# A change to a kernel

A Trainium2 kernel in raw Bass. Each change is traced through the code before it is run; then its result is given, and at the end why.

## The inputs

From the reference program:

~~~python
kernel_name = 'mk_perceiver_d1_seqx_r8_638a38'
~~~

The reference program's inputs, by name, type and shape:

~~~text
x: float32 [128, 32, 256]
ctx_1024: float32 [128, 257, 128]
L0_xattn_Wq: float32 [256, 2048]
L0_xattn_Wk: float32 [128, 2048]
L0_xattn_Wv: float32 [128, 2048]
L0_xattn_Wo: float32 [2048, 256]
L0_xattn_gq: float32 [128]
L0_xattn_gk: float32 [128]
L0_attn_mu_x: float32 [256]
L0_attn_Wx1: float32 [256, 160]
L0_attn_Wx2: float32 [5, 32, 256]
L0_attn_Wr: float32 [256, 128]
L0_attn_Ww1: float32 [256, 64]
L0_attn_Ww2: float32 [64, 128]
L0_attn_bw: float32 [128]
L0_attn_Wk: float32 [256, 128]
L0_attn_Wv: float32 [256, 256]
L0_attn_Wg: float32 [256, 256]
L0_attn_bonus: float32 [32, 4]
L0_attn_gn_w: float32 [8]
L0_attn_gn_b: float32 [8]
L0_attn_Wo: float32 [256, 256]
L0_ffn_w_gate: float32 [1024, 256]
L0_ffn_w_up: float32 [1024, 256]
L0_ffn_w_down: float32 [256, 1024]
~~~

## The kernel

This version passes the check below. Parts that the changes do not touch are left out, as marked.

~~~python
from contextlib import ExitStack
import concourse.bass as bass
from concourse import mybir
F32=mybir.dt.float32; F32R=mybir.dt.float32r; BF16=mybir.dt.bfloat16; I32=mybir.dt.int32
ACT=mybir.ActivationFunctionType; ALU=mybir.AluOpType; AX=mybir.AxisListType
P=128
MAGIC = 12582912.0
EPS = 1e-5
def new_semaphore(nc, held, name):
    held.append(nc.alloc_semaphore(name))
    return held[-1]
def ge(eng, sem, val):
    if isinstance(val, int) and val <= 0: return
    eng.wait_ge(sem, val)
def wait_apart(eng, mark, const, *waits):
    for sem, val in waits:
# ... lines 17 to 26 left out
def key_norms(nc, held, ctx_dram, wk_dram, rk_dram, wq_dram, wv_dram, wo_dram, wq, wk, wv, wo):
    B, SKV, C = ctx_dram.shape
    N = wk_dram.shape[1]
    H = N // P
    GROUPS = B // 4
    HALF = 4 * P
    CH = N // 2
    with ExitStack() as st:
        sb = lambda n, s, d: st.enter_context(nc.sbuf_tensor(n, s, d))
        pb = lambda n, s, d: st.enter_context(nc.psum_tensor(n, s, d))
        sem = lambda n: new_semaphore(nc, held, n)
        ident = sb("kn_ident", [P, P], F32)
# ... lines 39 to 59 left out
        keys = [pb(f"kn_keys{i}", [P, CH], F32) for i in range(3)]
# ... lines 61 to 216 left out
        def _(act):
# ... lines 218 to 223 left out
            def split_rows(m, j, loads):
                s, half = (j // 2) % 2, j % 2
# ... lines 226 to 285 left out
        def _(dve):
# ... lines 287 to 294 left out
            def double_rows(m, j):
                s, half = (j // 2) % 2, j % 2
# ... lines 297 to 308 left out
            def sums(m, j, n):
                kind, k, c = UNITS[n]
                if n == 0 and j % 2 == 0:
                    before = m // 2 - 1 if isinstance(m, int) else sums_g[0]
# ... lines 313 to 322 left out
                col = sums_column(j, k, c)
# ... lines 324 to 368 left out
        def _(pool):
# ... lines 370 to 385 left out
            def inverse_root(g, s, sums, width=8 * H):
# ... lines 387 to 412 left out
PER = 8
def query_norms(nc, held, x_dram, wq, wq_hi, wq_lo, xT_dram, rq_dram):
    B, SQ, DIM = x_dram.shape
    N = wq_hi.shape[2]
    H = N // P
# ... lines 418 to 420 left out
    with ExitStack() as st:
        def sb(n, s, d=F32): return st.enter_context(nc.sbuf_tensor("qn_" + n, s, d))
        def pb(n): return st.enter_context(nc.psum_tensor("qn_" + n, [P, 512], F32))
        def sem(n): return new_semaphore(nc, held, "qn_" + n)
        ident, mhalf = sb("ident", [P, P]), sb("mhalf", [P, H])
        x = [sb(f"x{n}", [P, DIM]) for n in range(4)]
        stats, mv = [sb(f"stats{n}", [P, 6]) for n in range(2)], [sb(f"mv{n}", [P, 2]) for n in range(4)]
        varx, rstd, shift = ([sb(f"{w}{n}", [P, 1]) for n in range(4)] for w in ("varx", "rstd", "shift"))
# ... lines 429 to 437 left out
        ident_ready, const_ready = sem("ident_ready"), sem("const_ready")
# ... lines 439 to 464 left out
        def _(pe):
            def columns(t):
                pe.wait_ge(xln_ready, t + 1)
                ge(pe, xlo_ready, t - 1)
                for a in range(2):
                    mm = pe.transpose(b_col[t % 2][:, a * P:(a + 1) * P], xln[t % 2][:, a * P:(a + 1) * P], ident[:, :])
                mm.then_inc(x_turned, 1)
# ... lines 472 to 567 left out
        def _(pool):
# ... lines 569 to 579 left out
            def inverse_root(t):
                pool.wait_ge(qss_ready, PARTS * (t + 1))
                ge(pool, rq_ready, 2 * t)
                pool.tensor_scalar(ms[:, :], qss[t % 2][:, :], 1.0 / P, 1e-5, ALU.mult, ALU.add).then_inc(rq_ready, 1)
                pool.wait_ge(rq_ready, 2 * t + 1)
                pool.tensor_tensor(rq[:, t, :], ms[:, :], mhalf[:, :], ALU.pow).then_inc(rq_ready, 1)
# ... lines 586 to 596 left out
def cross_attention(nc, held, x_dram, ctx_dram, wq, wk, wv, wo, qk_hi, qk_lo, vo_hi, vo_lo, gq_dram, gk_dram, rk_dram, xT_dram, rq_dram, vs_dram, ps_dram, x1_dram, weights, ident):
    B, SQ, DIM = x_dram.shape
    SKV, C = ctx_dram.shape[1:]
    N = wk.shape[1]
    H = N // P
    SBS = B // PER
    TOK = PER * SQ
# ... lines 604 to 608 left out
    with ExitStack() as st:
        def sb(n, s, d, stack=st): return stack.enter_context(nc.sbuf_tensor("ca_" + n, s, d))
        def pb(n, s, d, stack=st): return stack.enter_context(nc.psum_tensor("ca_" + n, s, d))
        def sem(n): return new_semaphore(nc, held, "ca_" + n)
# ... lines 613 to 709 left out
        xT = [sb(f"xT{n}", [P, 2, 2, TOK], F32R) for n in range(2)]
# ... lines 711 to 732 left out
        const_ready, diag_ready = sem("const_ready"), sem("diag_ready")
# ... lines 734 to 750 left out
        def live(b, n=B):
            return not isinstance(b, int) or 0 <= b < n
# ... lines 753 to 776 left out
        def u_pair(w, odd, n):
            half = slice(n % 2 * 2 * SQ, (n % 2 + 1) * 2 * SQ)
# ... lines 779 to 1022 left out
        def _(dve):
# ... lines 1024 to 1106 left out
            for k in range(H // 2):
                dve.wait_ge(vshi_ready, k + 1)
                ge(dve, vs_stored[k % 2], 32 * (k // 2))
                dve.tensor_tensor(pT_lo[:, k % 2, :], b_p[k % 2][:, :], pT_hi[:, k % 2, :].bitcast(F32), ALU.subtract).then_inc(vslo_ready, 1)
# ... lines 1111 to 1115 left out
        def _(pool):
            const = ident[0:1, 1:2]
            def split_rows(b, bb):
# ... lines 1119 to 1122 left out
                pool.tensor_tensor(row_lo[n][:, :, :], rows[n][:, :, :], row_hi[n][:, :, :].bitcast(F32), ALU.subtract).then_inc(split_ready, 1)
# ... lines 1124 to 1144 left out
            pool.wait_ge(const_ready, 4)
            last_key(0, 0)
            run(pool, slot)
def time_mixing(nc, held, x1_dram, mu_dram, wx1_dram, wx2_dram, wr_dram, ww1_dram, ww2_dram, bw_dram, wk_dram, wv_dram,
                wg_dram, bonus_dram, gw_dram, gb_dram, wo_dram, x2_dram, ff_dram, ff_cols, ff_scale):
    B, SQ, DIM = x1_dram.shape
    NMIX, RLO = wx2_dram.shape[0:2]
    NH, HQK = bonus_dram.shape
    DK, DV, GLO = wr_dram.shape[1], wv_dram.shape[1], ww1_dram.shape[1]
    HV = gw_dram.shape[0]
    F = ff_dram[0].shape[0]
    ST = HQK * HV
    T = 4
    GROUPS = SQ // T
    TOK = T * B
    ORDER = [1, 0, 2, 3, 4]
    with ExitStack() as st:
        def sb(n, s, d=F32): return st.enter_context(nc.sbuf_tensor("tm_" + n, s, d))
        def pb(n, w=512): return st.enter_context(nc.psum_tensor("tm_" + n, [P, w], F32))
        def sem(n): return new_semaphore(nc, held, "tm_" + n)
        ident = sb("ident", [P, P])
        wx1 = sb("wx1", [P, 2, NMIX * RLO])
        wx2, wx2l = sb("wx2", [P, DIM]), sb("wx2l", [RLO, DIM])
        wr, wk, wv, wg = sb("wr", [P, 2, DK]), sb("wk", [P, 2, DK]), sb("wv", [P, 2, DV]), sb("wg", [P, 2, DV])
        ww1, ww2 = sb("ww1", [P, 2, GLO]), sb("ww2", [GLO + 1, DK])
        wo = sb("wo", [P, 2, DIM])
        identb, ones = sb("identb", [P, P], BF16), sb("ones", [P, P])
        part, scale, inv = sb("part", [P, 6]), sb("scale", [P, 3]), sb("inv", [P, 3])
        mu, bonus = sb("mu", [P, 2]), sb("bonus", [P, DK])
# ... lines 1174 to 1176 left out
        junk, xn = sb("junk", [P, T, DIM]), sb("xn", [P, T, DIM])
        total, nmean, ssq, rstd, shiftn = (sb(w, [P, T]) for w in ("total", "nmean", "ssq", "rstd", "shiftn"))
        varx = sb("varx", [P, T])
        xT = [sb(f"xT{n}", [P, 2, B + TOK]) for n in range(2)]
        dT, xp = [sb(f"dT{n}", [P, 2, TOK]) for n in range(2)], sb("xp", [P, 2, TOK])
        z, zl = sb("z", [P, TOK]), sb("zl", [RLO, TOK])
        xm = [sb(f"xm{n}", [P, 2, TOK]) for n in range(NMIX)]
        hT = sb("hT", [GLO + 1, TOK])
# ... lines 1185 to 1187 left out
        sgT = [sb(f"sgT{n}", [P, 2, TOK]) for n in range(2)]
        prod = [sb(f"prod{n}", [P, NH, HV, HQK + 1]) for n in range(T)]
# ... lines 1190 to 1192 left out
        osq = sb("osq", [P, T * DV])
        var, std, ors = (sb(w, [P, T * NH]) for w in ("var", "std", "ors"))
# ... lines 1195 to 1206 stand in the diff
        ident_ready, const_ready = sem("ident_ready"), sem("const_ready")
        xg_loaded, xr_loaded, x2_stored = ([sem(f"{w}{n}") for n in range(2)] for w in ("xg_loaded", "xr_loaded", "x2_stored"))
        sum_ready, nmean_ready, ssq_ready, norm_ready, xn_ready = (sem(n) for n in ("sum_ready", "nmean_ready", "ssq_ready", "norm_ready", "xn_ready"))
        turned, xT_ready, tail_ready, dT_ready, xp_ready = (sem(n) for n in ("turned", "xT_ready", "tail_ready", "dT_ready", "xp_ready"))
        z_filled, z_ready, mix_filled, mix_ready, xm_ready = (sem(n) for n in ("z_filled", "z_ready", "mix_filled", "mix_ready", "xm_ready"))
        h_filled, h_ready = sem("h_filled"), sem("h_ready")
        r_filled, r_taken, k_filled, k_taken, v_filled, v_taken, dec_filled, dec_taken, g_filled, sg_ready = \
            (sem(n) for n in ("r_filled", "r_taken", "k_filled", "k_taken", "v_filled", "v_taken", "dec_filled", "dec_taken", "g_filled", "sg_ready"))
        dec_ready, kv_ready, rku_ready, own_ready, ownv_ready, scan = \
            (sem(n) for n in ("dec_ready", "kv_ready", "rku_ready", "own_ready", "ownv_ready", "scan"))
        osq_ready, var_ready, std_ready, ors_ready, on_ready = (sem(n) for n in ("osq_ready", "var_ready", "std_ready", "ors_ready", "on_ready"))
# ... lines 1218 to 1228 stand in the diff
            def load(j):
# ... lines 1230 to 1239 stand in the diff
                    sp.dma_start(raw[2 * n + h].rearrange("p (r n) -> p r n", r=4),
                                 ff_dram[n].rearrange("(h r p) n -> h p r n", h=2, p=P)[h]).then_inc(raw_loaded[n], 16)
            for h in range(2):
                sp.dma_start(raw[4 + h], ff_dram[2][h * P:(h + 1) * P, :]).then_inc(raw_loaded[2], 16)
            for w, d in ((wr, wr_dram), (wk, wk_dram), (wg, wg_dram), (ww1, ww1_dram), (wo, wo_dram)):
                sp.dma_start(w[:, :, :], d.rearrange("(a p) n -> p a n", p=P)).then_inc(w_loaded, 16)
            sp.dma_start(wx2[:, :], wx2_dram[0:4, :, :].rearrange("n r d -> (n r) d")).then_inc(w_loaded, 16)
            sp.dma_start(wx2l[:, :], wx2_dram[4, :, :]).then_inc(w_loaded, 16)
            sp.dma_start(ww2[0:GLO, :], ww2_dram).then_inc(w_loaded, 16)
            sp.dma_start(ww2[GLO:GLO + 1, :], bw_dram.rearrange("(a n) -> a n", a=1)).then_inc(w_loaded, 16)
            sp.dma_start(bonus[:, :], bonus_dram.rearrange("(a h) k -> a (h k)", a=1).broadcast_to((P, DK))).then_inc(w_loaded, 16)
# ... lines 1251 to 1257 stand in the diff
                sp.dma_start(x2_dram[:, T * j:T * (j + 1), :], x2[n][:, :, :]).then_inc(x2_stored[n], 16)
            load(2)
            load(3)
            load(4)
            for h in range(P // HV):
                for w, d in ((gw, gw_dram), (gb, gb_dram)):
                    sp.dma_start(w[h * HV:(h + 1) * HV, :], d.rearrange("(v a) -> v a", a=1)).then_inc(affine_loaded, 16)
            for j in range(GROUPS):
                if j + 5 < GROUPS:
                    load(j + 5)
                store(j)
            for n in range(2):
                sp.wait_ge(x2_stored[n], 16 * (GROUPS // 2))
        @block.tensor
        def _(pe):
# ... lines 1273 to 1288 stand in the diff
                    mm.then_inc(z_filled, 1)
            def mixing(j, q):
# ... lines 1291 to 1307 stand in the diff
            def hidden(j):
                pe.wait_ge(xm_ready, NM * j + 2)
# ... lines 1310 to 1318 left out
            def receptance(j):
                pe.wait_ge(xm_ready, NM * j + 4)
                freed(j, 1)
                tokens(b_a[1], xm[0], wr).then_inc(r_filled, 1)
            def decay(j):
                pe.wait_ge(h_ready, j + 1)
                for t in range(T):
                    mm = pe.matmul(b_a[0][:, t * DK:(t + 1) * DK], hT[:, t * P:(t + 1) * P], ww2[:, :], start=True, stop=True)
                mm.then_inc(dec_filled, 1)
            def keys(j):
                pe.wait_ge(xm_ready, NM * j + 6)
                pe.wait_ge(r_taken, j + 1)
                tokens(b_a[1], xm[2], wk).then_inc(k_filled, 1)
            def values(j):
                pe.wait_ge(xm_ready, NM * j + 8)
                for half in range(2):
                    pe.wait_ge(k_taken if half else dec_taken, j + 1)
                    for t in range(2):
                        s = slice((2 * half + t) * P, (2 * half + t + 1) * P)
                        for a in range(2):
                            mm = pe.matmul(b_a[half][:, t * DV:(t + 1) * DV], xm[3][:, a, s], wv[:, a, :], start=(a == 0), stop=(a == 1))
                    mm.then_inc(v_filled, 1)
            def gates(j):
# ... lines 1342 to 1347 stand in the diff
            def weight_sums():
# ... lines 1349 to 1371 stand in the diff
                    mm.then_inc(o_turned, 1)
            def output(j):
                pe.wait_ge(oT_ready, 2 * (j + 1))
                for t in range(T):
                    for a in range(2):
                        mm = pe.matmul(b_o[t // 2][:, (t % 2) * DIM:(t % 2 + 1) * DIM], oT[:, a, t * P:(t + 1) * P], wo[:, a, :],
                                       start=(a == 0), stop=(a == 1))
# ... lines 1379 to 1424 stand in the diff
            def sums(j):
                n = j % 2
                act.wait_ge(xg_loaded[n], 16 * (j // 2 + 1))
                ge(act, nmean_ready, j)
                for t in range(T):
                    s = act.activation(junk[:, t, :], xg[n][:, t, :], ACT.Copy, accum_out=total[:, t:t + 1])
# ... lines 1431 to 1438 left out
            def normalise(j):
# ... lines 1440 to 1442 left out
                for t in range(T):
                    s = act.activation(xn[:, t, :], xg[n][:, t, :], ACT.Identity, bias=shiftn[:, t:t + 1], scale=rstd[:, t:t + 1])
                s.then_inc(xn_ready, 1)
            def columns(j):
                n = j % 2
                ge(act, xm_ready, NM * (j - 1))
# ... lines 1449 to 1455 stand in the diff
                    act.activation(xT[1 - n][:, :, 0:B], xT[n][:, :, TOK:TOK + B], ACT.Copy).then_inc(tail_ready, 1)
            def low_rank(j):
                ge(act, mix_filled, NM * j)
                for k, out in enumerate((z[:, :], zl[:, :])):
                    act.wait_ge(z_filled, 2 * j + k + 1)
                    act.activation(out, b_a[k][0:out.shape[0], :], ACT.Tanh).then_inc(z_ready, 1)
# ... lines 1462 to 1467 left out
            def receptance(j):
                act.wait_ge(r_filled, j + 1)
                ge(act, scan, SC * (j - 1))
                ge(act, rku_ready, 2 * (j - 1))
                act.activation(rk[j % 2][:, :, 0:DK], tokens(b_a[1]), ACT.Copy).then_inc(r_taken, 1)
            def decay(j):
                n = j % 2
                act.wait_ge(dec_filled, j + 1)
                act.activation(dec[n][:, :, :], tokens(b_a[0]), ACT.Exp).then_inc(dec_taken, 1)
                act.wait_ge(dec_taken, j + 1)
                act.activation(dec[n][:, :, :], dec[n][:, :, :], ACT.Exp, scale=-1.0).then_inc(dec_ready, 1)
            def keys(j):
                act.wait_ge(k_filled, j + 1)
                ge(act, kv_ready, T * (j - 1))
                act.activation(rk[j % 2][:, :, DK:2 * DK], tokens(b_a[1]), ACT.Copy).then_inc(k_taken, 1)
            def values(j):
                ge(act, ownv_ready, T * (j - 1))
                for half in range(2):
                    act.wait_ge(v_filled, 2 * j + half + 1)
# ... lines 1487 to 1493 stand in the diff
            def affined(j):
                act.wait_ge(affine_loaded, 32 * (P // HV))
                for a in range(2):
                    act.wait_ge(o_turned, 2 * j + a + 1)
                    act.activation(b_o[a][:, :], b_o[a][:, :], ACT.Identity, bias=gb[:, 0:1], scale=gw[:, 0:1]).then_inc(affine, 1)
            def deviation(j):
                act.wait_ge(var_ready, j + 1)
                ge(act, ors_ready, j)
# ... lines 1502 to 1507 stand in the diff
                for a in range(2):
                    act.wait_ge(w_turned, 2 * n + a + 1)
# ... lines 1510 to 1550 stand in the diff
                normalise(j)
                if j == 0:
                    columns(0)
            low_rank(0)
            run(step)
        @block.vector
# ... lines 1557 to 1572 stand in the diff
                    dve.wait_ge(mix_filled, NM * j + 2 * q + a + 1)
                    dve.tensor_tensor(xm[ORDER[q]][:, a, :], b_t[a][:, :], dT[j % 2][:, a, :], ALU.mult).then_inc(mix_ready, 1)
            state = S[:, :].rearrange("p (h v k) -> p h v k", h=NH, k=HQK)
            def per_key(w):
                return w.rearrange("p (h k) -> p h k", k=HQK).unsqueeze(2).broadcast_to((P, NH, HV, HQK))
            def scan_out(j, n, t):
# ... lines 1579 to 1585 stand in the diff
            def scan_in(j, n, t):
                c = SC * j + 4 * t
                dve.wait_ge(scan, c + 1)
# ... lines 1589 to 1594 stand in the diff
                dve.tensor_tensor(state, state, kv[t][:, :, :, :], ALU.add).then_inc(scan, 1)
            def own_weights(j):
                dve.wait_ge(rku_ready, 2 * (j + 1))
                ge(dve, ownv_ready, T * j)
                dve.tensor_reduce(own[:, :, :].rearrange("p t h -> p (t h)"), rku[:, :, :].rearrange("p t (h k) -> p (t h) k", k=HQK),
                                  AX.X, ALU.add).then_inc(own_ready, 1)
            def variance(j):
                dve.wait_ge(osq_ready, j + 1)
                ge(dve, std_ready, j)
                dve.tensor_reduce(var[:, :], osq[:, :].rearrange("p (h v) -> p h v", v=HV), AX.X, ALU.add).then_inc(var_ready, 1)
            def inverse_root(j):
                dve.wait_ge(std_ready, j + 1)
                ge(dve, on_ready, j)
# ... lines 1608 to 1613 stand in the diff
                    dve.tensor_tensor(oT[:, a, :], b_o[a][:, :], sgT[n][:, a, :], ALU.mult).then_inc(oT_ready, 1)
            def residual(j, n):
                dve.wait_ge(xr_loaded[n], 16 * (j // 2 + 1))
                for h in range(2):
                    dve.wait_ge(o_filled, 2 * j + h + 1)
                    dve.tensor_tensor(x2[n][:, 2 * h:2 * h + 2, :].rearrange("p t d -> p (t d)"), b_o[h][:, :],
                                      x2[n][:, 2 * h:2 * h + 2, :].rearrange("p t d -> p (t d)"), ALU.add).then_inc(x2_ready, 1)
            def weight_parts(n):
                dve.wait_ge(raw_loaded[n], 32)
                for h in range(2):
# ... lines 1624 to 1630 stand in the diff
            def weight_values(n):
                dve.wait_ge(inv_ready, 1)
                for k in (2 * n, 2 * n + 1):
                    dve.tensor_scalar(raw[k], raw[k], inv[:, n:n + 1], 1.0, ALU.mult, ALU.min).then_inc(ternary, 1)
                for k in (2 * n, 2 * n + 1):
                    dve.wait_ge(ternary, 6 * n + 1 + k % 2)
# ... lines 1637 to 1700 stand in the diff
            make_identity(pool, ident, ident_ready)
# ... lines 1702 to 1708 stand in the diff
                ge(pool, norm_ready, 3 * j)
                pool.tensor_scalar(nmean[:, :], total[:, :], -1.0 / DIM, None, ALU.mult).then_inc(nmean_ready, 1)
            def inverse_std(j):
                pool.wait_ge(ssq_ready, j + 1)
                pool.tensor_scalar(varx[:, :], ssq[:, :], 1.0 / DIM, 1e-5, ALU.mult, ALU.add).then_inc(norm_ready, 1)
# ... lines 1714 to 1718 left out
            def mixing(j, q):
                for a in range(2):
                    pool.wait_ge(mix_ready, NM * j + 2 * q + a + 1)
                    x = xm[ORDER[q]][:, a, :]
                    pool.tensor_tensor(x, x, xT[j % 2][:, a, B:B + TOK], ALU.add).then_inc(xm_ready, 1)
            def outer(j, t):
                n = j % 2
                pool.wait_ge(v_taken, 2 * j + t // 2 + 1)
                ge(pool, scan, SC * (j - 1) + 4 * (t + 1))
                k_t = rk[n][:, t, DK:2 * DK].rearrange("p (h k) -> p h k", k=HQK).unsqueeze(2).broadcast_to((P, NH, HV, HQK))
                v_t = v[n][:, t, :].rearrange("p (h v) -> p h v", v=HV).unsqueeze(3).broadcast_to((P, NH, HV, HQK))
                pool.tensor_tensor(kv[t][:, :, :, :], k_t, v_t, ALU.mult).then_inc(kv_ready, 1)
            def own_products(j):
                n = j % 2
                pool.wait_ge(k_taken, j + 1)
                ge(pool, own_ready, j)
                pool.tensor_tensor(rku[:, :, :], rk[n][:, :, 0:DK], rk[n][:, :, DK:2 * DK], ALU.mult).then_inc(rku_ready, 1)
                pool.wait_ge(rku_ready, 2 * j + 1)
# ... lines 1737 to 1743 stand in the diff
                                   own[:, t, :].unsqueeze(2).broadcast_to((P, NH, HV)), ALU.mult).then_inc(ownv_ready, 1)
            def normed(j):
                pool.wait_ge(ors_ready, j + 1)
                w = o[j % 2][:, :, :].rearrange("p t (h v) -> p (t h) v", v=HV)
# ... lines 1748 to 1783 stand in the diff
            run(step)
def feed_forward(nc, held, x2_dram, wgT, wuT, wdT, wscale, had_dram, out_dram):
    B, SQ, DIM = x2_dram.shape
    F = wgT.shape[2]
    FC = F // P
    HF = F // 2
    TILES = SQ
    with ExitStack() as st:
        def sb(n, s, d=F32, stack=st): return stack.enter_context(nc.sbuf_tensor("ff_" + n, s, d))
        def pb(n, w=512, stack=st): return stack.enter_context(nc.psum_tensor("ff_" + n, [P, w], F32))
        def sem(n): return new_semaphore(nc, held, "ff_" + n)
        ident = sb("ident", [P, P])
# ... lines 1796 to 1808 left out
        fly = [sb(f"fly{n}", [P, F]) for n in range(2)]
        mid = [sb(f"mid{n}", [P, F]) for n in range(2)]
        flown = [sb(f"flown{n}", [P, F]) for n in range(2)]
        yT, qa2, q2T = sb("yT", [P, F]), sb("qa2", [P, F]), sb("q2T", [P, F], BF16)
        b_x, b_y, b_g, b_u = pb("b_x"), pb("b_y"), pb("b_g"), pb("b_u")
        b_t = [pb(f"b_t{n}") for n in range(2)]
        b_h = pb("b_h", 1024)
        x_col, rot, q_col, delta = b_x[:, 0:DIM], b_y[:, 0:DIM], b_y[:, 0:DIM], b_x[:, 0:DIM]
        had_loaded, id_ready, const_ready, had_ready = (sem(n) for n in ("had_loaded", "id_ready", "const_ready", "had_ready"))
# ... lines 1818 to 1831 left out
        def live(t):
            return not isinstance(t, int) or 0 <= t < TILES
# ... lines 1834 to 1866 left out
        def _(pe):
            def x_columns(t, n):
                pe.wait_ge(x_loaded[n % 4], 16 * ((t - n % 4) // 4 + 1) if isinstance(t, int) else 4 * (t - n % 4) + 16)
                ge(pe, out_ready, t - 5)
                for a in range(2):
                    mm = pe.transpose(x_col[:, a * P:(a + 1) * P], x[n % 4][:, a * P:(a + 1) * P], ident[:, :])
# ... lines 1873 to 1952 left out
        def _(act):
            def gate(t, n, h):
                act.wait_ge(g_filled, 2 * t + h + 1)
                act.wait_ge(quant, QN * t + 5)
                ge(act, hid_ready, 2 * t + h - 1)
                act.activation(sg[h][:, :], b_g[:, :], ACT.Silu, scale=cg[n % 4][:, 0:1]).then_inc(sg_ready, 1)
# ... lines 1959 to 2094 left out
def perceiver_layer(nc, x, ctx, wq, wk, wv, wo, gq, gk, mu, wx1, wx2, wr, ww1, ww2, bw, twk, twv, twg, bonus, gn_w, gn_b, two,
                    w_gate, w_up, w_down, hadamard, out):
    B, SQ, DIM = x.shape
# ... lines 2098 to 2101 left out
    xT = nc.dram_tensor("normed_columns", [B // PER, P, 2, 2, PER * SQ // P, P], F32).ap()
# ... lines 2103 to 2107 left out
    with ExitStack() as st:
        qk_hi, qk_lo = (st.enter_context(nc.sbuf_tensor(n, [P, 2, heads, P], F32R)) for n in ("qk_hi", "qk_lo"))
        vo_hi, vo_lo = (st.enter_context(nc.sbuf_tensor(n, [P, heads, DIM], F32R)) for n in ("vo_hi", "vo_lo"))
        ident = st.enter_context(nc.sbuf_tensor("ca_ident", [P, P], F32))
# ... lines 2112 to 2124 left out
    with ExitStack() as st:
        F = w_gate.shape[0]
# ... lines 2127 to 2153 left out
~~~

## The check

Each version is built for the chip and then run in the instruction-level simulator with its race detector on. The run must end, and the outputs must be finite and agree with the reference within bounds. A version can fail by a data race, a semaphore race, a deadlock, NaN or inf, wrong values, a read of memory that it has not written, or a refusal by the build. The simulator fills memory that was never written with NaN and refuses most reads of bytes that still belong to an earlier tile.

## Change 1, to the kernel above

~~~diff
--- before.py
+++ after.py
@@ -1195,12 +1195,12 @@
         oT = sb("oT", [P, 2, TOK])
         x2 = [sb(f"x2{n}", [P, T, DIM]) for n in range(2)]
         raw = [w.rearrange("p a b -> p (a b)") for w in (x2[0][:, :, :], x2[1][:, :, :], oT[:, :, :], o[1][:, :, :], sgT[1][:, :, :])] + [osq[:, :]]
-        tern = [prod[n // 2][:, :, :, :].rearrange("p h v k -> p (h v k)").bitcast(BF16)[:, (n % 2) * F:(n % 2 + 1) * F] for n in range(6)]
+        tern = [sb(f"tern{h}", [P, F], BF16) for h in range(2)]
         b_t = [pb(f"b_t{n}") for n in range(2)]
         b_a = [pb(f"b_a{n}") for n in range(2)]
         b_o = [pb(f"b_o{n}") for n in range(2)]
         S = pb("S", ST * NH)
-        w_loaded, wv_ready, affine_loaded = sem("w_loaded"), sem("wv_ready"), sem("affine_loaded")
+        first_loaded, w_loaded, wv_ready, affine_loaded = sem("first_loaded"), sem("w_loaded"), sem("wv_ready"), sem("affine_loaded")
         raw_loaded = [sem(f"raw_loaded{n}") for n in range(3)]
         ones_ready, identb_ready, part_ready, sum_filled, scale_ready, inv_ready, ternary, w_turned, cols_ready = \
             (sem(n) for n in ("ones_ready", "identb_ready", "part_ready", "sum_filled", "scale_ready", "inv_ready", "ternary", "w_turned", "cols_ready"))
@@ -1218,11 +1218,11 @@
         o_turned, affine, oT_ready, o_filled, x2_ready = (sem(n) for n in ("o_turned", "affine", "oT_ready", "o_filled", "x2_ready"))
         block = st.enter_context(nc.Block())
         NM, SC = 10, 4 * T
-        WEIGHTS = 14
+        WEIGHTS = 10
         def live(j):
             return 0 <= j < GROUPS
         def run(step):
-            for i in range(-1, GROUPS + 2):
+            for i in range(-1, GROUPS + 1):
                 step(i)
         @block.sync
         def _(sp):
@@ -1230,10 +1230,10 @@
                 ge(sp, xn_ready, j - 1)
                 sp.dma_start(xg[j % 2][:, :, :], x1_dram[:, T * j:T * (j + 1), :]).then_inc(xg_loaded[j % 2], 16)
             load(0)
-            sp.dma_start(wx1[:, :, :], wx1_dram.rearrange("(a p) n -> p a n", p=P)).then_inc(w_loaded, 16)
-            sp.dma_start(wv[:, :, :], wv_dram.rearrange("(a p) n -> p a n", p=P)).then_inc(w_loaded, 16)
+            sp.dma_start(wx1[:, :, :], wx1_dram.rearrange("(a p) n -> p a n", p=P)).then_inc(first_loaded, 16)
+            sp.dma_start(wv[:, :, :], wv_dram.rearrange("(a p) n -> p a n", p=P)).then_inc(first_loaded, 16)
             for a in range(2):
-                sp.dma_start(mu[:, a:a + 1], mu_dram[a * P:(a + 1) * P].rearrange("(p a) -> p a", a=1)).then_inc(w_loaded, 16)
+                sp.dma_start(mu[:, a:a + 1], mu_dram[a * P:(a + 1) * P].rearrange("(p a) -> p a", a=1)).then_inc(first_loaded, 16)
             load(1)
             for n in range(2):
                 for h in range(2):
@@ -1251,7 +1251,7 @@
             def store(j):
                 n = j % 2
                 if j < 2:
-                    sp.wait_ge(ternary, 18)
+                    sp.wait_ge(w_turned, 6)
                 ge(sp, x2_stored[n], 16 * (j // 2))
                 sp.dma_start(x2[n][:, :, :], x1_dram[:, T * j:T * (j + 1), :]).then_inc(xr_loaded[n], 16)
                 sp.wait_ge(x2_ready, 2 * (j + 1))
@@ -1273,16 +1273,21 @@
             pe.wait_ge(ident_ready, 2)
             def columns(j):
                 pe.wait_ge(xn_ready, j + 1)
-                ge(pe, mix_ready, NM * (j - 1) + 2)
+                ge(pe, x2_ready, 2 * (j - 2))
+                if j == 1:
+                    pe.wait_ge(xT_ready, 2)
+                    pe.wait_ge(xp_ready, 2)
+                if j == 2:
+                    pe.wait_ge(cols_ready, 2)
                 for a in range(2):
                     for t in range(T):
-                        mm = pe.transpose(b_t[a][:, t * P:(t + 1) * P], xn[:, t, a * P:(a + 1) * P], ident[:, :])
+                        mm = pe.transpose(b_o[a][:, t * P:(t + 1) * P], xn[:, t, a * P:(a + 1) * P], ident[:, :])
                     mm.then_inc(turned, 1)
             def low_rank(j):
                 pe.wait_ge(xp_ready, 2 * (j + 1))
                 for k, (m0, m1) in enumerate(((0, P), (P, NMIX * RLO))):
                     if j == 1:
-                        pe.wait_ge(z_ready, k + 1)
+                        pe.wait_ge(v_taken, k + 1)
                     ge(pe, sg_ready, 2 * (j - 2) + k + 1)
                     for a in range(2):
                         mm = pe.matmul(b_a[k][0:m1 - m0, :], wx1[:, a, m0:m1], xp[:, a, :], start=(a == 0), stop=(a == 1))
@@ -1291,17 +1296,15 @@
                 c = ORDER[q]
                 if q == 0:
                     pe.wait_ge(z_ready, 2 * (j + 1))
-                if q == 1 and live(j + 1):
-                    pe.wait_ge(xT_ready, 2 * (j + 2))
                 for a in range(2):
                     ge(pe, mix_ready, NM * j + 2 * q + a - 1)
-                    if j == 0:
-                        pe.wait_ge(xT_ready, a + 1)
                     w, zz = (wx2[RLO * c:RLO * (c + 1), a * P:(a + 1) * P], z[RLO * c:RLO * (c + 1), :]) if c < 4 \
                         else (wx2l[:, a * P:(a + 1) * P], zl[:, :])
                     pe.matmul(b_t[a][:, :], w, zz, start=True, stop=True).then_inc(mix_filled, 1)
             def freed(j, k):
-                if live(j + 1):
+                if j == 0:
+                    pe.wait_ge(z_ready, k + 1)
+                elif live(j + 1):
                     pe.wait_ge(z_ready, 2 * (j + 1) + k + 1)
                 else:
                     pe.wait_ge(sg_ready, 2 * (j - 1) + k + 1)
@@ -1342,6 +1345,8 @@
                 pe.wait_ge(xm_ready, NM * (j + 1))
                 for f in range(2):
                     pe.wait_ge(v_taken, 2 * j + f + 1)
+                    if j == 0:
+                        pe.wait_ge(z_ready, f + 3)
                     for a in range(2):
                         mm = pe.matmul(b_a[f][:, :], wg[:, a, f * P:(f + 1) * P], xm[4][:, a, :], start=(a == 0), stop=(a == 1))
                     mm.then_inc(g_filled, 1)
@@ -1349,23 +1354,26 @@
                 pe.wait_ge(ones_ready, 1)
                 pe.wait_ge(part_ready, 6)
                 for h in range(2):
-                    mm = pe.matmul(b_o[0][:, 0:3], ones[:, :], part[:, 3 * h:3 * h + 3], start=(h == 0), stop=(h == 1))
+                    mm = pe.matmul(S[:, 0:3], ones[:, :], part[:, 3 * h:3 * h + 3], start=(h == 0), stop=(h == 1))
                 mm.then_inc(sum_filled, 1)
             def turn_weight(n):
                 pe.wait_ge(identb_ready, 1)
                 pe.wait_ge(scale_ready, 2)
                 pe.wait_ge(ternary, 6 * (n + 1))
+                pe.wait_ge(xT_ready, 2 * (n + 2))
+                pe.wait_ge(xp_ready, 2 * (n + 2))
                 for a in range(2):
                     ge(pe, cols_ready, 2 * (n - 1) + a + 1)
                     out = b_o[a][:, :].bitcast(BF16)
                     for r in range(8):
                         half, col = (r // 4, (r % 4) * DIM + a * P) if n < 2 else (r % 2, (4 * a + r // 2) * P)
-                        mm = pe.transpose(out[:, r * P:(r + 1) * P], tern[2 * n + half][:, col:col + P], identb[:, :])
+                        mm = pe.transpose(out[:, r * P:(r + 1) * P], tern[half][:, col:col + P], identb[:, :])
                     mm.then_inc(w_turned, 1)
             def turn_normed(j):
                 pe.wait_ge(cols_ready, 6)
                 pe.wait_ge(on_ready, j + 1)
-                ge(pe, x2_ready, 2 * j)
+                pe.wait_ge(xT_ready, 2 * min(j + 4, GROUPS))
+                pe.wait_ge(xp_ready, 2 * min(j + 4, GROUPS))
                 for a in range(2):
                     for t in range(T):
                         mm = pe.transpose(b_o[a][:, t * P:(t + 1) * P], o[j % 2][:, t, a * P:(a + 1) * P], ident[:, :])
@@ -1379,46 +1387,53 @@
                     if t % 2:
                         mm.then_inc(o_filled, 1)
             def step(i):
-                now, mixed, back = live(i), live(i + 1), live(i - 2)
+                now, mixed, before = live(i), live(i + 1), live(i - 1)
+                def mix(q):
+                    if mixed:
+                        mixing(i + 1, q)
                 if now:
                     hidden(i)
                     receptance(i)
-                if mixed:
-                    mixing(i + 1, 0)
-                if live(i + 2):
-                    columns(i + 2)
-                if mixed:
-                    mixing(i + 1, 1)
-                if i == -1:
-                    turn_weight(0)
+                if i != 0:
+                    mix(0)
+                    if live(i + 2):
+                        columns(i + 2)
                 if now:
                     decay(i)
                     keys(i)
-                if i == 0:
-                    turn_weight(2)
-                if mixed:
-                    mixing(i + 1, 2)
-                if back:
-                    turn_normed(i - 2)
+                if i != 0:
+                    mix(1)
                 if now:
                     values(i)
-                if mixed:
-                    mixing(i + 1, 3)
-                if back:
-                    output(i - 2)
+                if i == -1:
+                    weight_sums()
+                if i == 0:
+                    low_rank(1)
+                    turn_weight(0)
+                    mix(0)
+                    columns(2)
+                    mix(1)
+                mix(2)
                 if now:
                     gates(i)
-                if mixed:
-                    mixing(i + 1, 4)
-                if live(i + 2):
+                if before:
+                    turn_normed(i - 1)
+                mix(3)
+                if i == 0:
+                    turn_weight(1)
+                mix(4)
+                if before:
+                    output(i - 1)
+                if i > 0 and live(i + 2):
                     low_rank(i + 2)
-                if i == -1:
-                    turn_weight(1)
+                if i == 0:
+                    low_rank(2)
+                    turn_weight(2)
             columns(0)
-            weight_sums()
+            pe.wait_ge(first_loaded, 16 * 4)
+            low_rank(0)
             pe.wait_ge(w_loaded, 16 * WEIGHTS)
             pe.wait_ge(wv_ready, 2)
-            low_rank(0)
             run(step)
         @block.scalar
         def _(act):
@@ -1449,7 +1464,7 @@
                 ge(act, xp_ready, 2 * (j - 1))
                 for a in range(2):
                     act.wait_ge(turned, 2 * j + a + 1)
-                    act.activation(xT[n][:, a, B:B + TOK], b_t[a][:, :], ACT.Copy).then_inc(xT_ready, 1)
+                    act.activation(xT[n][:, a, B:B + TOK], b_o[a][:, :], ACT.Copy).then_inc(xT_ready, 1)
                 if live(j + 1):
                     act.wait_ge(xT_ready, 2 * (j + 1))
                     ge(act, dT_ready, 2 * j)
@@ -1487,7 +1502,6 @@
                     act.activation(v[j % 2][:, 2 * half:2 * half + 2, :].rearrange("p t d -> p (t d)"), b_a[half][:, :], ACT.Copy).then_inc(v_taken, 1)
             def gates(j):
                 ge(act, oT_ready, 2 * (j - 1))
-                act.wait_ge(ternary, 18)
                 for f in range(2):
                     act.wait_ge(g_filled, 2 * j + f + 1)
                     act.activation(sgT[j % 2][:, f, :], b_a[f][:, :], ACT.Silu).then_inc(sg_ready, 1)
@@ -1502,6 +1516,7 @@
                 act.activation(std[:, :], var[:, :], ACT.Sqrt, bias=eps[:, 0:1], scale=1.0 / HV).then_inc(std_ready, 1)
             def scan_squares(j):
                 act.wait_ge(scan, SC * j + SC - 1)
+                act.wait_ge(w_turned, 6)
                 ge(act, var_ready, j)
                 act.activation(osq[:, :], o[j % 2][:, :, :].rearrange("p t d -> p (t d)"), ACT.Square).then_inc(osq_ready, 1)
             def weight_columns(n):
@@ -1510,41 +1525,43 @@
                     out = ff_cols[n][:, a, :] if n < 2 else ff_cols[n][:, 4 * a:4 * a + 4, :].rearrange("p c o -> p (c o)")
                     act.activation(out, b_o[a][:, :].bitcast(BF16), ACT.Copy).then_inc(cols_ready, 1)
             def step(i):
-                now, ahead = live(i), live(i + 3)
+                now, ahead, before = live(i), live(i + 3), live(i - 1)
                 if now:
                     hidden(i)
+                    receptance(i)
                 if ahead:
                     sums(i + 3)
+                if i != 0 and live(i + 2):
+                    columns(i + 2)
                 if now:
-                    receptance(i)
-                if live(i - 2):
-                    deviation(i - 2)
-                if live(i + 2):
-                    columns(i + 2)
+                    decay(i)
+                if before:
+                    scan_squares(i - 1)
+                if now:
+                    keys(i)
                 if ahead:
                     squares(i + 3)
-                if i == -1:
-                    weight_columns(0)
-                if now:
-                    decay(i)
-                    keys(i)
-                if i == 0:
-                    weight_columns(2)
-                if live(i - 2):
-                    affined(i - 2)
                 if now:
                     values(i)
+                if before:
+                    deviation(i - 1)
+                if i == 0:
+                    low_rank(1)
+                    weight_columns(0)
+                    columns(2)
                 if ahead:
                     normalise(i + 3)
                 if now:
                     gates(i)
-                if live(i - 1):
-                    scan_squares(i - 1)
-                if live(i + 2):
+                if before:
+                    affined(i - 1)
+                if i == 0:
+                    weight_columns(1)
+                if i >= 0 and live(i + 2):
                     low_rank(i + 2)
-                if i == -1:
-                    weight_columns(1)
-            act.wait_ge(const_ready, 5)
+                if i == 0:
+                    weight_columns(2)
+            act.wait_ge(const_ready, 4)
             for j in range(2):
                 sums(j)
                 squares(j)
@@ -1557,16 +1574,15 @@
         def _(dve):
             def shift(j):
                 n = j % 2
-                now = xT[n][:, :, B:B + TOK]
-                dve.wait_ge(xT_ready, 2 * j + 2)
                 ge(dve, tail_ready, j)
                 ge(dve, mix_ready, NM * (j - 1))
                 for a in range(2):
-                    dve.tensor_tensor(dT[n][:, a, :], xT[n][:, a, 0:TOK], now[:, a, :], ALU.subtract).then_inc(dT_ready, 1)
+                    dve.wait_ge(xT_ready, 2 * j + a + 1)
+                    dve.tensor_tensor(dT[n][:, a, :], xT[n][:, a, 0:TOK], b_o[a][:, :], ALU.subtract).then_inc(dT_ready, 1)
                 ge(dve, z_filled, 2 * j)
                 for a in range(2):
                     dve.wait_ge(dT_ready, 2 * j + a + 1)
-                    dve.scalar_tensor_tensor(out=xp[:, a, :], in0=dT[n][:, a, :], scalar=mu[:, a:a + 1], in1=now[:, a, :],
+                    dve.scalar_tensor_tensor(out=xp[:, a, :], in0=dT[n][:, a, :], scalar=mu[:, a:a + 1], in1=b_o[a][:, :],
                                              op0=ALU.mult, op1=ALU.add).then_inc(xp_ready, 1)
             def mixing(j, q):
                 for a in range(2):
@@ -1579,7 +1595,6 @@
                 c = SC * j + 4 * t
                 if t == 0:
                     dve.wait_ge(dec_ready, j + 1)
-                    dve.wait_ge(w_turned, 6)
                 ge(dve, scan, c)
                 dve.tensor_tensor(prod[t][:, :, :, 0:HQK], state, per_key(rk[n][:, t, 0:DK]), ALU.mult).then_inc(scan, 1)
                 dve.tensor_tensor(state, state, per_key(dec[n][:, t, :]), ALU.mult).then_inc(scan, 1)
@@ -1589,6 +1604,8 @@
                 dve.wait_ge(ownv_ready, T * j + t + 1)
                 if t == 0:
                     ge(dve, o_turned, 2 * (j - 1))
+                    if j == 1:
+                        dve.wait_ge(w_turned, 6)
                 dve.tensor_reduce(o[n][:, t, :].rearrange("p (h v) -> p h v", v=HV), prod[t][:, :, :, :], AX.X, ALU.add).then_inc(scan, 1)
                 dve.wait_ge(scan, c + 2)
                 dve.wait_ge(kv_ready, T * j + t + 1)
@@ -1608,6 +1625,8 @@
                 dve.reciprocal(ors[:, :], std[:, :]).then_inc(ors_ready, 1)
             def gate(j, n):
                 ge(dve, o_filled, 2 * j)
+                if j == 0:
+                    dve.wait_ge(w_turned, 6)
                 for a in range(2):
                     dve.wait_ge(affine, 2 * j + a + 1)
                     dve.wait_ge(sg_ready, 2 * j + a + 1)
@@ -1624,7 +1643,7 @@
                     dve.tensor_reduce(part[:, 3 * h + n:3 * h + n + 1], raw[2 * n + h], AX.X, ALU.add, apply_absolute_value=True).then_inc(part_ready, 1)
             def weight_scales():
                 dve.wait_ge(sum_filled, 1)
-                dve.tensor_scalar(scale[:, :], b_o[0][:, 0:3], 1.0 / (F * DIM), EPS, ALU.mult, ALU.max).then_inc(scale_ready, 1)
+                dve.tensor_scalar(scale[:, :], S[:, 0:3], 1.0 / (F * DIM), EPS, ALU.mult, ALU.max).then_inc(scale_ready, 1)
                 dve.wait_ge(scale_ready, 1)
                 dve.reciprocal(inv[:, :], scale[:, :]).then_inc(inv_ready, 1)
                 dve.tensor_scalar(ff_scale[:, :], scale[:, :], 1.0 / 127.0, None, ALU.mult).then_inc(scale_ready, 1)
@@ -1637,64 +1656,75 @@
                     dve.tensor_scalar(raw[k], raw[k], -1.0, MAGIC, ALU.max, ALU.add).then_inc(ternary, 1)
                 for k in (2 * n, 2 * n + 1):
                     dve.wait_ge(ternary, 6 * n + 3 + k % 2)
-                    dve.tensor_scalar(tern[k], raw[k], -MAGIC, None, ALU.add).then_inc(ternary, 1)
+                    ge(dve, w_turned, 2 * n)
+                    dve.tensor_scalar(tern[k % 2][:, :], raw[k], -MAGIC, None, ALU.add).then_inc(ternary, 1)
             def step(i):
-                mixed, before, back = live(i + 1), live(i - 1), live(i - 2)
+                now, mixed, before = live(i), live(i + 1), live(i - 1)
                 def mix(q):
                     if mixed:
                         mixing(i + 1, q)
-                def out(t):
-                    if before:
-                        scan_out(i - 1, (i - 1) % 2, t)
-                def into(t):
-                    if before:
-                        scan_in(i - 1, (i - 1) % 2, t)
-                if back:
-                    variance(i - 2)
-                out(0)
-                into(0)
+                def out(j, t):
+                    if live(j):
+                        scan_out(j, j % 2, t)
+                def into(j, t):
+                    if live(j):
+                        scan_in(j, j % 2, t)
+                out(i - 1, 2)
+                into(i - 1, 2)
+                if i != 0:
+                    mix(0)
+                out(i - 1, 3)
+                into(i - 1, 3)
+                if i != 0 and live(i + 2):
+                    shift(i + 2)
+                if before:
+                    variance(i - 1)
+                if i != 0:
+                    mix(1)
+                if i == -1:
+                    weight_parts(1)
+                    weight_parts(2)
+                    weight_scales()
+                    clear_state()
+                if now:
+                    own_weights(i)
+                if before:
+                    inverse_root(i - 1)
+                if i == 0:
+                    weight_values(0)
+                out(i, 0)
+                if i == 0:
+                    mix(0)
+                    shift(2)
+                    mix(1)
+                mix(2)
+                into(i, 0)
+                if before:
+                    gate(i - 1, (i - 1) % 2)
+                mix(3)
+                if i == 0:
+                    weight_values(1)
+                out(i, 1)
+                mix(4)
+                into(i, 1)
                 if i == 0:
                     weight_values(2)
-                mix(0)
-                if back:
-                    inverse_root(i - 2)
-                out(1)
-                if live(i + 2):
-                    shift(i + 2)
-                mix(1)
-                into(1)
-                mix(2)
-                out(2)
-                if back:
-                    gate(i - 2, i % 2)
-                into(2)
-                if i == -1:
-                    weight_values(1)
-                mix(3)
-                out(3)
-                if live(i):
-                    own_weights(i)
-                if back:
-                    residual(i - 2, i % 2)
-                into(3)
-                mix(4)
+                if before:
+                    residual(i - 1, (i - 1) % 2)
+            def clear_state():
+                dve.memset(S[:, :], 0.0).then_inc(const_ready, 1)
             dve.memset(mhalf[:, :], -0.5).then_inc(const_ready, 1)
             dve.memset(eps[:, :], 1e-5).then_inc(const_ready, 1)
             dve.memset(hT[GLO:GLO + 1, :], 1.0).then_inc(const_ready, 1)
-            dve.memset(S[:, :], 0.0).then_inc(const_ready, 1)
             dve.memset(xT[0][:, :, 0:B], 0.0).then_inc(const_ready, 1)
-            for n in range(3):
-                weight_parts(n)
-            dve.wait_ge(w_loaded, 16 * WEIGHTS)
+            weight_parts(0)
+            dve.wait_ge(first_loaded, 16 * 4)
+            shift(0)
             dve.tensor_reduce(vmean[:, :], wv[:, :, :].rearrange("p a (h v) -> p (a h) v", v=HV), AX.X, ALU.add).then_inc(wv_ready, 1)
             dve.wait_ge(wv_ready, 1)
             dve.scalar_tensor_tensor(out=wv[:, :, :].rearrange("p a (h v) -> p (a h) v", v=HV),
                                      in0=vmean[:, :].unsqueeze(2).broadcast_to((P, 2 * NH, HV)), scalar=-1.0 / HV,
                                      in1=wv[:, :, :].rearrange("p a (h v) -> p (a h) v", v=HV), op0=ALU.mult, op1=ALU.add).then_inc(wv_ready, 1)
-            dve.wait_ge(const_ready, 5)
-            shift(0)
-            weight_scales()
-            weight_values(0)
             run(step)
         @block.gpsimd
         def _(pool):
@@ -1702,7 +1732,7 @@
             pool.memset(ones[:, :], 1.0).then_inc(ones_ready, 1)
             pool.wait_ge(ident_ready, 2)
             pool.tensor_copy(identb[:, :], ident[:, :]).then_inc(identb_ready, 1)
-            pool.wait_ge(const_ready, 5)
+            pool.wait_ge(const_ready, 4)
             def mean(j):
                 pool.wait_ge(sum_ready, j + 1)
                 ge(pool, ssq_ready, j)
@@ -1737,7 +1767,6 @@
                 pool.tensor_tensor(rku[:, :, :], rku[:, :, :], bonus[:, :].unsqueeze(1).broadcast_to((P, T, DK)), ALU.mult).then_inc(rku_ready, 1)
             def own_values(j, t):
                 pool.wait_ge(own_ready, j + 1)
-                pool.wait_ge(w_turned, 6)
                 pool.wait_ge(v_taken, 2 * j + t // 2 + 1)
                 ge(pool, scan, SC * (j - 1) + 4 * t + 3)
                 pool.tensor_tensor(prod[t][:, :, :, HQK], v[j % 2][:, t, :].rearrange("p (h v) -> p h v", v=HV),
@@ -1748,36 +1777,39 @@
                 pool.tensor_tensor(w, w, ors[:, :].unsqueeze(2).broadcast_to((P, T * NH, HV)), ALU.mult).then_inc(on_ready, 1)
             def step(i):
                 now, before, mixed = live(i), live(i - 1), live(i + 1)
+                def mix(q):
+                    if mixed:
+                        mixing(i + 1, q)
                 if before:
-                    outer(i - 1, 2)
+                    outer(i - 1, 3)
+                if i != 0:
+                    mix(0)
                 if live(i + 3):
                     mean(i + 3)
-                if mixed:
-                    mixing(i + 1, 0)
-                if live(i - 2):
-                    normed(i - 2)
-                if before:
-                    own_values(i - 1, 2)
-                    own_values(i - 1, 3)
-                    outer(i - 1, 3)
-                if mixed:
-                    mixing(i + 1, 1)
+                if i == -1:
+                    mix(1)
+                if now:
+                    own_products(i)
+                    outer(i, 0)
+                    own_values(i, 0)
                 if live(i + 3):
                     inverse_std(i + 3)
+                if before:
+                    normed(i - 1)
+                if i == 0:
+                    mix(0)
+                if i != -1:
+                    mix(1)
                 if now:
-                    own_products(i)
-                if mixed:
-                    mixing(i + 1, 2)
+                    own_values(i, 1)
+                    outer(i, 1)
+                mix(2)
+                mix(3)
                 if now:
-                    outer(i, 0)
-                if mixed:
-                    mixing(i + 1, 3)
-                if now:
-                    outer(i, 1)
-                    own_values(i, 0)
-                    own_values(i, 1)
-                if mixed:
-                    mixing(i + 1, 4)
+                    own_values(i, 2)
+                    own_values(i, 3)
+                    outer(i, 2)
+                mix(4)
             for j in range(2):
                 mean(j)
                 inverse_std(j)
~~~

### Trace

1. Hunks in order.
- `tern` becomes two own SBUF tiles of `[P, F]` BF16. `first_loaded` is added, `WEIGHTS` goes 14 to 10, and `run` ends one trip earlier.
- Sync: `wx1`, `wv` and `mu` signal `first_loaded`; `store` waits `w_turned` 6.
- PE: `columns` writes `b_o` under new waits. `low_rank`, `mixing`, `freed` and `gates` change waits, and `weight_sums` writes `S`. `turn_weight` and `turn_normed` wait on `xT_ready` and `xp_ready`. `step` and the prologue are reordered.
- ACT: `columns` reads `b_o`, `gates` loses its `ternary` wait, `scan_squares` gains `w_turned` 6, `step` is reordered, and the `const_ready` target is 4.
- DVE: `shift` reads `b_o`, `w_turned` waits move, `weight_scales` reads `S`, `tern` writes wait `w_turned`, `step` is reordered, and `clear_state` is new.
- Pool: `const_ready` 4, one `w_turned` wait removed, `step` reordered.

2. Does `WEIGHTS = 10` match the loads? The five-weight loop gives 5; `wx2`, `wx2l`, the two parts of `ww2` and `bonus` give 5 more. `first_loaded` gets `wx1`, `wv` and two `mu` loads, and is awaited at `16 * 4` by PE and DVE. Both counts agree.

3. Does the first `shift(0)` read `xT[0][:, :, 0:B]` safely, now that DVE no longer waits on `const_ready` itself? The fourth increment is that memset. ACT waits `const_ready, 4` before any `columns`, and DVE waits `xT_ready, 1`, so the memset is ordered through ACT.

4. `shift` and ACT `columns` both read `b_o[a]`. DVE waits `xT_ready, 2 * j + a + 1` first, so ACT has left bank a while it may still read the other bank. The Trainium skill's PSUM page makes two engines on one bank and quadrant a collision, even for reads, and different banks clean. Each of these DVE operations has one PSUM tensor input.

5. Can `S` still hold the weight sums when the scan starts? PE raises `sum_filled`, DVE reads `S[:, 0:3]`, waits `scale_ready, 1`, and then `clear_state` zeroes `S`. Before `out(0, 0)`, `own_weights(0)` waits `rku_ready, 2`. That needs `k_taken`, hence PE `keys(0)` with `xm_ready, 6`. The last of those six comes from Pool's `mixing(0, 2)`, which waits `mix_ready` for DVE's `mixing(0, 2)`, issued after the memset. Also, `weight_values(0)` waits on its own later DVE increments. The clear is ordered before use.

6. Is any raw weight overwritten early?
- `raw[0]` and `raw[1]` are `x2`: `store` waits `w_turned, 6`.
- `oT`: `gate(0)` waits 6. `o[1]`: `scan_out` for j = 1 waits 6. `osq`: `scan_squares` waits 6.
- `sgT[1]`: `gates(1)` has no direct wait, but ACT step 0 ends with `weight_columns(2)`, whose last wait is `w_turned, 6`.
- `tern[k % 2]` for n = 1 waits `w_turned, 2`, and for n = 2 waits 4.

All are protected.

7. PE trip i = -1: before it come `columns(0)` and `low_rank(0)`. The trip runs `mixing(0, 0)`, `columns(1)`, `mixing(0, 1)`, `weight_sums`, then q = 2 to 4. `columns(1)` waits `xT_ready, 2` and `xp_ready, 2`, both supplied by ACT `columns(0)` and DVE `shift(0)`. At the end of the trip, groups 0 and 1 have been turned, so `xT_ready` can reach 4.

8. PE trip i = 0: `hidden(0)`, `receptance(0)`, `decay(0)`, `keys(0)`, `values(0)`, `low_rank(1)`, then `turn_weight(0)`. Its wait is `2 * (n + 2)` = 4 on both semaphores. ACT `columns(1)` and DVE `shift(1)` belong to their i = -1 trips, so 4 arrives. `weight_columns(0)` on ACT then frees `b_o` for `columns(2)`, which waits `cols_ready, 2`. ACT calls `weight_columns(0)` before `columns(2)`, so no cycle forms here.

9. `turn_weight(1)` comes later in the same trip and waits `2 * (1 + 2)` = 6. PE has issued `columns(2)`, ACT copies it, and DVE runs `shift(2)` before `mix(1)`. The count 6 is reachable.

10. `turn_weight(2)` closes trip 0:

`if i == 0: low_rank(2); turn_weight(2)`

Its waits are `pe.wait_ge(xT_ready, 2 * (n + 2))` and the same for `xp_ready`, both 8. Who raises `xT_ready` to 8? ACT `columns(j)` adds one for each a, two per group, confirmed by its own wait `xT_ready, 2 * (j + 1)`. Groups 0, 1 and 2 make 6. Values 7 and 8 come from ACT `columns(3)`, which waits `turned, 7` and 8. Those come from PE `columns(3)`, called as `columns(i + 2)` in trip i = 1, behind the blocked wait on the same queue. `tail_ready` is a separate semaphore and adds nothing. `xp_ready` also needs `shift(3)`, in DVE trip 1, behind the same data. The wait cannot be met.

11. Would the next trip run if step 10 were absent? `columns(j)` has `ge(pe, x2_ready, 2 * (j - 2))`. For j = 3, in PE trip 1, that is 2. `x2_ready` rises by two per `residual`. `residual(0)` waits `o_filled` from `output(0)`, which PE issues later in trip 1, after `columns(3)`. This is a second closed cycle. For a middle trip i = 5, `columns(7)` asks for 10, while outputs 0 to 3 give only 8, so the same shortfall repeats. The last trip, `i = GROUPS`, has no `columns` call.

12. Does anything on PE's path fail earlier? `gates(0)` waits `z_ready, f + 3`; PE `low_rank(1)` came before and ACT runs its own `low_rank(1)` before `gates(0)`. That ACT call needs `mix_filled, 10`, complete after trip -1. `low_rank(2)` waits `sg_ready, 1` and 2, supplied by ACT `gates(0)`. PE therefore does reach `turn_weight(2)`.

13. Space: the two `tern` tiles add 4 KiB per partition if F = 1024, and the full allocation is left out, so no total can be formed.

14. Weighing: the loads, aliases, banks and the `S` clear closed. The unmet wait for 8 in `turn_weight(2)` holds on every schedule, since it waits for work later on its own queue; step 11 is a second cycle behind it. The other engines will drain into waits that depend on PE, such as ACT `weight_columns(2)` on `w_turned, 5`. The forecast is a run that stops without ending.

Verdict before the run: it deadlocks (chance of passing: 3 in 100).

### Result

The version deadlocked.

~~~text
DeadlockException: Deadlock detected!
simulate(): machine quiescent with 13 timeline(s) still parked — deadlock:
  Core 0: PE waits for ACT, ACT waits for PE.
  The program has branches, so an instruction said to be still to come may never run.
  Core 0: PE is stuck at I-15513 (EventSemaphore, just before kernel.py:1370): tm_xT_ready (Sem130) is 6 and must be >= 8. ACT I-16391 (Activation, kernel.py:1467) would add 1, but comes 11 instructions after I-16374, where ACT is stuck; 9 more instructions would add to it.
  Core 0: ACT is stuck at I-16374 (Activation, kernel.py:1526): tm_w_turned (Sem114) is 4 and must be >= 5. PE I-15521 (Matmult, kernel.py:1370) would add 1, but comes 8 ins
~~~

## Trying a fix

Step 10 holds: PE has tm_xT_ready 6 against 8, ACT has tm_w_turned 4 against 5; the message is cut. `turn_weight(2)` needs 6. Step 11's slip is mended too: `columns(j)` needs `2 * (j - 3)`, plus `cols_ready` 6 at j = 3, after `turn_weight(2)`.

~~~diff
--- before.py
+++ after.py
@@ -1274,5 +1274,5 @@
             def columns(j):
                 pe.wait_ge(xn_ready, j + 1)
-                ge(pe, x2_ready, 2 * (j - 2))
+                ge(pe, x2_ready, 2 * (j - 3))
                 if j == 1:
                     pe.wait_ge(xT_ready, 2)
@@ -1280,4 +1280,6 @@
                 if j == 2:
                     pe.wait_ge(cols_ready, 2)
+                if j == 3:
+                    pe.wait_ge(cols_ready, 6)
                 for a in range(2):
                     for t in range(T):
@@ -1361,6 +1363,6 @@
                 pe.wait_ge(scale_ready, 2)
                 pe.wait_ge(ternary, 6 * (n + 1))
-                pe.wait_ge(xT_ready, 2 * (n + 2))
-                pe.wait_ge(xp_ready, 2 * (n + 2))
+                pe.wait_ge(xT_ready, 2 * min(n + 2, 3))
+                pe.wait_ge(xp_ready, 2 * min(n + 2, 3))
                 for a in range(2):
                     ge(pe, cols_ready, 2 * (n - 1) + a + 1)
~~~

Groups 0 to 2 supply the 6 that `turn_weight(2)` now asks. `columns(3)` then waits for `weight_columns(2)` to empty `b_o`, and `columns(j)` from j = 4 waits for `residual(j - 4)`, whose `output` PE issued one trip earlier. No wait needs later PE work. The final trips lack `columns`, but `on_ready` follows the earlier `residual` through DVE order. The main risk is a race in the reordered steps or left-out waits that the deadlock hid. Chance of passing: 80 in 100.

The patched version passed the check.

The run confirms that the patched version ends with right outputs and no race; it was not run on a chip. The patch cures the fault: every target that it changes now rests on work already issued on PE. The added `cols_ready` wait is needed because `columns(3)` writes `b_o`, which `weight_columns(2)` reads. The `x2_ready` and `cols_ready` hunks were not tested alone, and the printed lines show no further place to mend.

## Why change 1 failed

The rule comes from the code: a queue cannot pass a wait whose increment depends on work later in that same queue. Before the change, `columns` wrote `b_t` and `turn_weight` wrote `b_o`, so `turn_weight` needed no wait on `xT_ready` or `xp_ready`, and `columns` none on `x2_ready`. With `b_o` shared, each wait may ask only for readers of what PE has already put there.

A chip would hang too (not run): the skill page on hangs names unsatisfiable semaphore waits as a cause.

The trace in hindsight. Step 10 decided it and matches the message in both counts. Step 11's second cycle is also real by the code, though no run met it alone. The patched version does not have it, because its `x2_ready` target for `columns(3)` is 0, and for `columns(7)` it is 8, which outputs 0 to 3 give.

One detail of step 6 is false: for j = 1 the wait on `w_turned`, 6 stands in `scan_in`, not in `scan_out`. It comes just before the `tensor_reduce` that writes `o[1]`, so the protection of that alias still holds.

The first result settles that PE reaches `turn_weight(2)` and ACT `weight_columns(2)`. Step 13's space total rested on left-out lines; the build did produce a program.

To carry over. When a change makes two kinds of work share a buffer, such as turned weights and per-group columns in one bank, compare each wait's target with the groups already issued on the waiting queue at that call, including the one-off calls at the end of a trip. A target formula that fits n = 0 and n = 1 needs its last n checked as well.
